# A change to a kernel

A Trainium2 kernel in raw Bass. Each change is traced through the code before it is run; then its result is given, and at the end why.

## The inputs

The reference program's inputs, by name, type and shape:

~~~text
x: float32 [8, 112, 1024]
ctx_4096: float32 [8, 375, 1024]
L0_attn_W_in: float32 [4096, 1024]
L0_attn_conv_w: float32 [2048, 4]
L0_attn_conv_b: float32 [2048]
L0_attn_W_x: float32 [96, 2048]
L0_attn_W_dt: float32 [2048, 64]
L0_attn_b_dt: float32 [2048]
L0_attn_A_log: float32 [2048, 16]
L0_attn_D: float32 [2048]
L0_attn_W_out: float32 [1024, 2048]
L0_ffn_router_weight: float32 [64, 1024]
L0_ffn_router_bias: float32 [64]
L0_ffn_expert_bias: float32 [64, 1024]
~~~

## The kernel

This version passes the check below. Parts that the changes do not touch are left out, as marked.

~~~python
import concourse.bass as bass
from concourse import mybir
from contextlib import ExitStack
F32 = mybir.dt.float32
F32R = mybir.dt.float32r
ALU = mybir.AluOpType
ACT = mybir.ActivationFunctionType
AX = mybir.AxisListType
B, L, H = 8, 112, 1024
DI, NS, R, KC = 2048, 16, 64, 4
SK = 375
E = 64
P = 128
G, GB = 2, 4
GT = GB * L
NI, NK = DI // P, H // P
NQ, QI = 4, 4
QD = QI * P
SSM = R + 2 * NS
SC = SK // 3
LN_EPS, RMS_EPS = 1e-5, 1e-6
LAG = 2
STEPS = NS * GB
SOFT_AT = 10
LOG_EXP = "natural_log_exp_and_others"
def small_jobs():
    order = []
    for g in range(G):
        order += [("ssm", g)]
        if g:
            order += [("y", g - 1, NQ - 1, i) for i in range(QI)]
        order += [("ssm_tokens", g), ("ssm_back", g)]
        order += [("dt", g, 0, i) for i in range(QI)]
        for dq in range(NQ):
            if dq:
                order += [("y", g, dq - 1, i) for i in range(QI)]
            if dq < NQ - 1:
                order += [("dt", g, dq + 1, i) for i in range(QI)]
    order += [("y", G - 1, NQ - 1, i) for i in range(QI)]
    return {what: n for n, what in enumerate(order)}
MISC = small_jobs()
def job_bank(what):
    kind, i = what[0], what[-1]
    return (i + 1) % 2 if kind in ("y", "dt") else {"ssm": 0, "ssm_tokens": 1, "ssm_back": 0}[kind]
EARLY = 4
QUAD_JOBS = 7
STRIDE = STEPS // QUAD_JOBS
def group_jobs():
    jobs = []
    for g, kind in enumerate(("x", "out")):
        n = EARLY
        jobs += [(kind, g, i) for i in range(EARLY)]
        for dq in range(NQ):
            jobs += [(kind, g, n + i) for i in range(QUAD_JOBS - QI)]
            jobs += [("gate", g, QI * dq + i) for i in range(QI)]
            n += QUAD_JOBS - QI
    return jobs
JOBS = group_jobs()
GROUP_JOBS = len(JOBS) // G
def job_of(it, p):
    return it // NQ * GROUP_JOBS + EARLY + it % NQ * QUAD_JOBS + p
def small_after(it, p):
    g, dq = it // NQ, it % NQ
    if p < 2 and dq > 0:
        return [("y", g, dq - 1, 2 * p + i) for i in range(2)]
    if 2 <= p < 4 and dq < NQ - 1:
        return [("dt", g, dq + 1, 2 * (p - 2) + i) for i in range(2)]
    return []
def x_done(it):
    return EARLY + (it + 1) * (QUAD_JOBS - QI)
def weight_use(m):
    return 2 * (m // GROUP_JOBS + 1) + m
def tail_uses():
    order = []
    for g in range(G):
        for what, parts in (("out", 2), ("xT1", 2), ("scores", 1), ("eT", 1), ("pv", 2), ("xT2", 2), ("logits", 1),
                            ("wT", 1), ("mix", 2)):
            order += [(what, b, k) for b in range(GB * g, GB * (g + 1)) for k in range(parts)]
    return order
TAIL = tail_uses()
TAIL_AT = {what: n for n, what in enumerate(TAIL)}
def decoder_layer(nc, x, ctx, ctx_t, w_in, w_out, w_x, w_dt, conv_w, conv_b, b_dt, a_log, d_skip,
                  w_router, b_router, e_bias, out):
    bc_rows = nc.dram_tensor("bc_rows", (G, 2 * NS, GT), F32, kind="Internal").ap()
    with ExitStack() as stack:
        def sb(name, shape, dtype=F32):
            return stack.enter_context(nc.sbuf_tensor(name, shape, dtype))
        def bank(name):
            return stack.enter_context(nc.psum_tensor(name, [P, 512], F32))
        def sem(name):
            return stack.enter_context(nc.semaphore(name))
        xs = sb("xs", [P, G, NI, GT])
        xnT = sb("xnT", [P, NK, B * L])
        c_region = sb("c_region", [P, NS * GT])
        arena = sb("arena", [P, 4 * QI * GT])
        u_region = sb("u_region", [P, 2 * QI * GT])
        gate = sb("gate", [P, QI, GT])
        tmp = sb("tmp", [P, GB * QD])
        h = sb("h", [P, 4, QI, L])
        raw = sb("raw", [P, GT])
        y_side = sb("y_side", [P, 2, GT])
        wr = sb("wr", [P, 2, NK * P])
        wdt = sb("wdt", [R, 2, QD])
        ident = sb("ident", [P, P])
        ssm_t = sb("ssm_t", [SSM, GT])
        b_ring = sb("b_ring", [P, 2, GT])
        nrm = sb("nrm", [L, G, GB, SSM])
        ms = sb("ms", [L, 3, GB])
        stats = sb("stats", [L, GB, 16])
        sm = sb("sm", [L, GB, 16])
        cw = sb("cw", [P, NI, KC])
        cb = sb("cb", [P, NI])
        bdt = sb("bdt", [P, NI])
        dsk = sb("dsk", [P, NI])
        a_neg = sb("a_neg", [P, NI, NS])
        rb = sb("rb", [1, E])
        ones = sb("ones", [1, L])
        eps_ln = sb("eps_ln", [P, 1])
        c_bc = c_region[:, :].rearrange("p (n t) -> p n t", n=NS)
        w_first = arena[:, 0:4 * NK * P].rearrange("p (s n) -> p s n", s=4)
        dt = arena[:, 0:2 * QI * GT].rearrange("p (s i t) -> p s i t", s=2, i=QI)
        decay = arena[:, 2 * QI * GT:].rearrange("p (s b i t) -> p s b i t", s=2, b=GB, i=QI)
        u = u_region[:, :].rearrange("p (s i t) -> p s i t", s=2, i=QI)
        xt0 = [c_region[0:L, s * H:(s + 1) * H] for s in range(4)]
        xn0 = [c_region[0:L, (4 + s) * H:(5 + s) * H] for s in range(3)]
        h_flat = h[:, :, :, :].rearrange("p s i t -> p (s i t)")
        tok = h_flat[0:L, 0:GB * SSM].rearrange("p (b d) -> p b d", b=GB)
        tok_sq = h_flat[0:L, GB * SSM:2 * GB * SSM].rearrange("p (b d) -> p b d", b=GB)
        y_t = tmp[0:L, :].rearrange("p (b d) -> p b d", b=GB)
        lin = tmp[:, 0:QI * GT].rearrange("p (i t) -> p i t", i=QI)
        kT = c_region[:, 0:2 * NK * SK].rearrange("p (s k c) -> p s k c", s=2, k=NK)
        rw = c_region[:, 2 * NK * SK:2 * NK * SK + NK * E].rearrange("p (k e) -> p k e", k=NK)
        kv = arena[0:SC, 0:2 * 3 * H].rearrange("p (s c n) -> p s c n", s=2, c=3)
        xs_free = xs[:, 0, :, :].rearrange("p i t -> p (i t)")
        xt = [xs_free[0:L, s * H:(s + 1) * H] for s in range(GB)]
        xn = [xs_free[0:L, (GB + s) * H:(GB + s + 1) * H] for s in range(GB - 1)] + [tmp[0:L, 0:H]]
        q_b = [u_region[:, s * NK * L:(s + 1) * NK * L].rearrange("p (k t) -> p k t", k=NK) for s in range(GB)]
        gate_flat = gate[:, :, :].rearrange("p i t -> p (i t)")
        e_b = [gate_flat[0:L, s * SK:(s + 1) * SK] for s in range(GB)]
# ... lines 140 to 144 left out
        Y = [bank(f"y{b}") for b in range(GB)]
        BB = bank("b")
        DB = [bank(f"drive{k}") for k in range(2)]
        ACC = bank("acc")
        TB = Y + [ACC, DB[1]]
        OB = [BB, DB[0]]
# ... lines 151 to 226 left out
        TAIL_READ = {"out": (x1_added, 2), "xT1": (q1_ready, 2), "scores": (e_ready, 1), "eT": (eT_ready, 1),
                     "pv": (x2_added, 2), "xT2": (q2_ready, 2), "logits": (er_ready, 1), "wT": (wT_ready, 1),
                     "mix": (mixed, 2)}
        def misc_read(m):
            what = list(MISC)[m]
            it = NQ * what[1] + what[2] if len(what) > 2 else 0
            return {"ssm": lambda: (ssm_rows, 2 * what[1] + 1), "ssm_tokens": lambda: (ssm_chain, 7 * what[1] + 1),
                    "ssm_back": lambda: (ssm_rows, 2 * what[1] + 2), "dt": lambda: (lin_done, QI * it + what[3] + 1),
                    "y": lambda: (y_copied, QI * (it - what[1]) + what[3] + 1) if what[2] < NQ - 1 else
                    (y_skip, QI * it + what[3] + 1)}[what[0]]()
        def acc_read(m):
            kind, g, i = JOBS[m]
            if kind == "gate":
                return gate_raw, QI * NQ * g + i + 1
            if kind == "x":
                return raw_copied, i + 1
            return o_copied, i + 1
        def job_source(m):
            kind, g, i = JOBS[m]
            return {"x": w_in[i, :, :], "gate": w_in[NI + i, :, :], "out": w_out[i, :, :]}[kind]
        block = stack.enter_context(nc.Block())
        @block.sync
        def _(sp):
            def load_x(b):
                sp.dma_start(xt0[b % 4], x[b, :, :]).then_inc(x_in[b % 4], 16)
            def load_first(i):
                sp.dma_start(w_first[:, i % 4, :], w_in[i, :, :]).then_inc(wf_in[i % 4], 16)
            def load_weights(n, source):
                if n >= 2:
                    sp.wait_ge(w_used, n - 1)
                sp.dma_start(wr[:, n % 2, 0:source.shape[1]], source).then_inc(w_in_sem[n % 2], 16)
            def load_job(m):
                load_weights(weight_use(m), job_source(m))
            def load_wdt(it):
                if it >= 2:
                    sp.wait_ge(misc_full, MISC[("dt", (it - 2) // NQ, (it - 2) % NQ, QI - 1)] + 1)
                dq = it % NQ
                sp.dma_start(wdt[:, it % 2, :], w_dt[:, dq * QD:(dq + 1) * QD]).then_inc(wdt_in[it % 2], 16)
            def load_b(state):
                if state >= 2:
                    sp.wait_ge(b_full, state - 1)
                sp.dma_start(b_ring[:, state % 2, :],
                             bc_rows[state // (NQ * NS), state % NS, :].partition_broadcast(P))\
                  .then_inc(b_in[state % 2], 16)
# ... lines 271 to 282 left out
                sp.wait_ge(xn_ready, b - GB + 1)
                load_x(b)
            for i in range(4, NI):
                sp.wait_ge(xf_full, i - 3)
                load_first(i)
            for g in range(G):
                if g:
                    for hf in range(2):
                        load_weights(weight_use(GROUP_JOBS * g) - 2 + hf, w_x[hf, :, :])
                    load_wdt(NQ * g)
                for m in range(2):
                    load_job(GROUP_JOBS * g + m)
                sp.wait_ge(ssm_rows, 2 * g + 2)
                sp.dma_start(bc_rows[g, :, :], ssm_t[R:SSM, :]).then_inc(bc_stored, 16)
                sp.wait_ge(bc_stored, 16 * (g + 1))
                for n in range(2):
                    load_b(g * NQ * NS + n)
                if g:
                    sp.wait_ge(hc_done, NQ * STEPS)
                for k in range(4):
                    part = bc_rows[g, NS + 4 * k:NS + 4 * k + 4, :].rearrange("n t -> (n t)")
                    sp.dma_start(c_region[:, 4 * k * GT:4 * (k + 1) * GT],
                                 part.partition_broadcast(P)).then_inc(c_in[k], 16)
                    load_job(GROUP_JOBS * g + 2 + k)
                for dq in range(NQ):
                    it = NQ * g + dq
                    if dq < NQ - 1:
                        load_wdt(it + 1)
                    for n in range(NS):
                        if dq < NQ - 1 or n < NS - 2:
                            load_b(it * NS + n + 2)
                        for p in range(QUAD_JOBS):
                            if (STRIDE * p + STRIDE + 1) // GB == n and job_of(it, p) + 2 < GROUP_JOBS * (g + 1):
                                load_job(job_of(it, p) + 2)
                    if (STRIDE * QUAD_JOBS + 1) // GB == NS and dq < NQ - 1:
                        load_job(job_of(it, QUAD_JOBS - 1) + 2)
            def load_kT(b):
                if b >= 2:
                    sp.wait_ge(tail_full, TAIL_AT[("scores", b - 2, 0)] + 1)
                sp.dma_start(kT[:, b % 2, :, :], ctx_t[b, :, :, :]).then_inc(t_kT[b % 2], 16)
            def load_kv(b):
                if b >= 2:
                    sp.wait_ge(tail_full, TAIL_AT[("pv", b - 2, 1)] + 1)
                sp.dma_start(kv[:, b % 2, :, :], ctx[b, :, :].rearrange("(c p) n -> p c n", p=SC))\
                  .then_inc(t_kv[b % 2], 16)
            def load_rows(b):
                sp.dma_start(xt[b % GB], x[b, :, :]).then_inc(t_x[b % GB], 16)
            sp.wait_ge(w_used, weight_use(JOBS.index(("out", 1, NI - 1))) + 1)
            for b in range(GB):
                load_rows(b)
            n0 = weight_use(len(JOBS) - 1) + 1
            for j in range(2):
                load_weights(n0 + j, w_out[j, :, :])
            sp.wait_ge(hc_done, 2 * NQ * STEPS)
            sp.dma_start(rw, w_router).then_inc(const_in, 16)
            sp.dma_start(eb[0:E, :], e_bias).then_inc(const_in, 16)
            for b in range(2):
                load_kT(b)
                load_kv(b)
            for j in range(2, 2 * NK):
                load_weights(n0 + j, w_out[j, :, :])
                if j in (5, 9, 11):
                    what, b0 = {5: (load_kT, 2), 9: (load_kv, 2), 11: (load_kT, 4)}[j]
                    what(b0)
                    what(b0 + 1)
            load_kv(4)
            load_kv(5)
            for b in range(GB):
                sp.wait_ge(mixed, 2 * b + 2)
                sp.dma_start(out[b, :, :], xt[b]).then_inc(t_out[b], 16)
            for b in range(GB):
                sp.wait_ge(t_out[b], 16)
                load_rows(GB + b)
            for b in (6, 7):
                load_kT(b)
            for b in (6, 7):
                load_kv(b)
            for b in range(GB, B):
                sp.wait_ge(mixed, 2 * b + 2)
                sp.dma_start(out[b, :, :], xt[b % GB]).then_inc(t_out[b % GB], 16)
            for s in range(GB):
                sp.wait_ge(t_out[s], 32)
        @block.gpsimd
        def _(pool):
            pool.memset(ident[:, :], 0.0).then_inc(ident_ok, 1)
            pool.memset(ones[:, :], 1.0)
            pool.memset(eps_ln[:, :], LN_EPS).then_inc(ident_ok, 1)
            pool.wait_ge(ident_ok, 2)
            pool.affine_select(out=ident[:, :], in_=ident[:, :], compare_op=ALU.not_equal, fill=1.0, base=0,
                               pattern=[[-1, P]], channel_multiplier=1).then_inc(ident_ok, 1)
            pool.wait_ge(xf_full, NI)
            pool.memset(decay[:, :, :, :, 0:1].rearrange("p s b i t -> p (s b i) t"), 0.0).then_inc(zero_cols, 1)
            def dt_times_x(it, i):
                g, dq = it // NQ, it % NQ
                pool.wait_ge(dt_ready, QI * it + i + 1)
                if it >= 2:
                    pool.wait_ge(drive_done, (it - 1) * STEPS)
                pool.tensor_tensor(u[:, it % 2, i, :], dt[:, it % 2, i, :], xs[:, g, QI * dq + i, :],
                                   ALU.mult).then_inc(u_ready, 1)
            def y_gate(it, i):
                g, dq = it // NQ, it % NQ
                pool.wait_ge(y_skip, QI * it + i + 1)
                pool.wait_ge(gate_silu, it + 1)
                col = xs[:, g, QI * dq + i, :]
                pool.tensor_tensor(col, col, gate[:, i, :], ALU.mult).then_inc(y_ready, 1)
            for g in range(G):
                for i in range(QI):
                    dt_times_x(NQ * g, i)
                for dq in range(NQ):
                    it = NQ * g + dq
                    for n in range(NS):
                        if dq == 0 and n % 4 == 0:
                            pool.wait_ge(c_in[n // 4], 16 * (g + 1))
                        for b in range(GB):
                            step = it * STEPS + n * GB + b
                            if dq > 0 and 4 * n + b in (20, 22, 27, 29):
                                y_gate(it - 1, (20, 22, 27, 29).index(4 * n + b))
                            if b % 2 == 0 and dq < NQ - 1 and n >= NS - 2:
                                dt_times_x(it + 1, 2 * (n - NS + 2) + b // 2)
                            pool.wait_ge(scan_done, step + 1)
                            c_n = c_bc[:, n, b * L:(b + 1) * L].unsqueeze(1).to_broadcast([P, QI, L])
                            pool.tensor_tensor(h[:, b, :, :], h[:, b, :, :], c_n, ALU.mult).then_inc(hc_done, 1)
                for i in range(QI):
                    y_gate(NQ * (g + 1) - 1, i)
        @block.scalar
        def _(act):
            def norm_scale(s, count, mv, lv, rs):
                act.wait_ge(mv, count)
                act.activation(stats[:, s, 14:15], stats[:, s, 13:14], ACT.Ln, bias=eps_ln[0:L, :]).then_inc(lv, 1)
                act.wait_ge(lv, count)
                act.activation(stats[:, s, 15:16], stats[:, s, 14:15], ACT.Exp, scale=-0.5).then_inc(rs, 1)
            def conv_start(psum, i, g):
                act.activation(xs[:, g, i, :], psum[:, 0:GT], ACT.Identity,
                               bias=cb[:, i:i + 1], scale=cw[:, i, KC - 1:KC]).then_inc(conv_started, 1)
            def norm_columns(b):
                for half in range(2):
                    act.wait_ge(lnT_full, 2 * b + half + 1)
                    act.copy(xnT[:, 4 * half:4 * half + 4, b * L:(b + 1) * L],
                             Y[2 + half][:, 0:4 * L].rearrange("p (k t) -> p k t", k=4)).then_inc(lnT_used, 1)
            act.preload_act_table_set(LOG_EXP)
            act.wait_ge(ident_ok, 3)
            norm_scale(0, 1, mv_ready, lv_ready, rstd_ready)
            for b in range(GB):
                if b < GB - 1:
                    norm_scale(b + 1, b + 2, mv_ready, lv_ready, rstd_ready)
                norm_columns(b)
            act.wait_ge(const_in, 16 * 6)
            act.activation(a_neg[:, :, :], a_neg[:, :, :], ACT.Exp).then_inc(a_exp, 1)
            for i in range(NI):
                if i < GB:
                    norm_scale(i, GB + i + 1, mv_ready, lv_ready, rstd_ready)
                act.wait_ge(xf_full, i + 1)
                conv_start(Y[i % 2], i, 0)
                if i < GB:
                    norm_columns(GB + i)
                else:
                    done = range(GB) if i == GB else range(i - 1, i)
                    act.wait_ge(conv_chain, 3 * i)
                    part = xs[:, 0, done[0]:i, :]
                    act.activation(part, part, ACT.Silu).then_inc(x_silu, len(done))
            act.wait_ge(conv_chain, 3 * NI)
            part = xs[:, 0, NI - 1, :]
            act.activation(part, part, ACT.Silu).then_inc(x_silu, 1)
            act.preload_act_table_set(LOG_EXP)
            def ssm_norm(g):
                act.wait_ge(misc_full, MISC[("ssm", g)] + 1)
                act.copy(ssm_t[:, :], DB[0][0:SSM, 0:GT]).then_inc(ssm_rows, 1)
                act.wait_ge(ssm_chain, 7 * g + 1)
                act.activation(tok_sq, tok, ACT.Square).then_inc(sq_ready, 1)
                act.wait_ge(ms_ready, g + 1)
                act.activation(ms[:, :, :], ms[:, :, :], ACT.Ln).then_inc(ms_log, 1)
                act.wait_ge(ms_log, g + 1)
                act.activation(ms[:, :, :], ms[:, :, :], ACT.Exp, scale=-0.5).then_inc(rs_ready, 1)
                early(g, 0)
                act.wait_ge(misc_full, MISC[("ssm_back", g)] + 1)
                act.copy(ssm_t[:, :], DB[0][0:SSM, 0:GT]).then_inc(ssm_rows, 1)
            def soft_start(it, i):
                g, dq = it // NQ, it % NQ
                what = ("dt", g, dq, i)
                act.wait_ge(misc_full, MISC[what] + 1)
                act.activation(lin[:, i, :], (ACC if dq else DB[job_bank(what)])[:, 0:GT], ACT.Identity,
                               bias=bdt[:, QI * dq + i:QI * dq + i + 1]).then_inc(lin_done, 1)
            def soft_abs(it, i=slice(None), count=QI):
                act.wait_ge(lin_done, QI * (it + 1))
                if it >= 2:
                    act.wait_ge(u_ready, QI * (it - 1))
                act.activation(dt[:, it % 2, i, :], lin[:, i, :], ACT.Abs).then_inc(abs_done, count)
            def soft_exp_abs(it, i=slice(None), first=0, count=QI):
                d = dt[:, it % 2, i, :]
                act.wait_ge(abs_done, QI * it + first + count)
                act.activation(d, d, ACT.Exp, scale=-1.0).then_inc(soft_exp, count)
            def soft_log(it, i=slice(None), first=0, count=QI):
                d = dt[:, it % 2, i, :]
                act.wait_ge(soft_exp, QI * it + first + count)
                act.activation(d, d, ACT.Ln, bias=1.0).then_inc(soft_done, count)
            def decay_tile(it, n, i):
                state = it * NS + n
                act.wait_ge(dt_ready, QI * it + i + 1)
                if i == 0:
                    if state >= 2:
                        act.wait_ge(scan_done, GB * (state - 1))
                tile = QI * (it % NQ) + i
                a = act.activation(decay[:, state % 2, :, i, 1:L],
                                   dt[:, it % 2, i, :].rearrange("p (b t) -> p b t", b=GB)[:, :, 1:L],
                                   ACT.Exp, scale=a_neg[:, tile, n:n + 1])
                if i == QI - 1:
                    a.then_inc(decay_ready, 1)
            def b_copy(state):
                act.wait_ge(b_in[state % 2], 16 * (state // 2 + 1))
                if state:
                    act.wait_ge(drive_done, GB * state)
                act.copy(BB[:, 0:GT], b_ring[:, state % 2, :]).then_inc(b_full, 1)
            def x_silus(first, last):
                act.wait_ge(conv_chain, 3 * (NI + last))
                part = xs[:, 1, first:last, :]
                act.activation(part, part, ACT.Silu).then_inc(x_silu, last - first)
            def gate_silus(it):
                act.wait_ge(gate_raw, QI * (it + 1))
                act.activation(gate[:, :, :], gate[:, :, :], ACT.Silu).then_inc(gate_silu, 1)
                act.preload_act_table_set(LOG_EXP)
            def y_rows(it):
                act.wait_ge(dt_ready, QI * (it + 1))
                for b in range(GB):
                    act.wait_ge(yT_done, (it + 1) * STEPS - GB + b + 1)
                    act.copy(y_t[:, b, :], Y[b][0:L, :]).then_inc(y_out, 1)
            def projected(m):
                kind, g, i = JOBS[m]
                act.wait_ge(w_used, weight_use(m) + 1)
                if kind == "gate":
                    it = NQ * g + i // QI
                    if it:
                        act.wait_ge(y_ready, QI * it)
                    act.copy(gate[:, i % QI, :], ACC[:, 0:GT]).then_inc(gate_raw, 1)
                elif kind == "x":
# ... lines 517 to 526 left out
            def y_copy(it, i):
                g = it // NQ
                act.wait_ge(misc_full, MISC[("y", g, it % NQ, i)] + 1)
                n = QI * (it - g) + i
                if i >= 2:
                    act.wait_ge(y_skip, QI * it + i - 1)
                elif it:
                    act.wait_ge(y_skip, QI * it)
                act.copy(y_side[:, i % 2, :], ACC[:, 0:GT]).then_inc(y_copied, 1)
            def small_copy(what):
                kind, g, dq, i = what
                (y_copy if kind == "y" else soft_start)(NQ * g + dq, i)
            def from_pe(it, when):
                for p in range(QUAD_JOBS):
                    end = STRIDE * p + STRIDE + 1
                    if end == when:
                        projected(job_of(it, p))
                    for k, what in enumerate(small_after(it, p)):
                        if end + 1 + k == when:
                            small_copy(what)
            def early(g, j):
                projected(GROUP_JOBS * g + j)
            for g in range(G):
# ... lines 550 to 567 left out
                for dq in range(NQ):
                    it = NQ * g + dq
                    for n in range(NS):
                        from_pe(it, n * GB)
                        for i in range(QI):
# ... lines 573 to 576 left out
                            if i == 1:
                                from_pe(it, n * GB + 1)
                        if n == 0 and dq == 0:
                            early(g, 3)
                        if n == 0 and dq > 0:
                            projected(job_of(it - 1, QUAD_JOBS - 1))
                        from_pe(it, n * GB + 2)
                        if n < NS - 1 or dq < NQ - 1:
                            b_copy(it * NS + n + 1)
                        from_pe(it, n * GB + 3)
                        if dq < NQ - 1 and n == SOFT_AT:
                            soft_abs(it + 1)
                        if dq < NQ - 1 and n == SOFT_AT + 1:
                            soft_exp_abs(it + 1)
                        if dq < NQ - 1 and n == SOFT_AT + 2:
                            soft_log(it + 1)
                        if n == 0 and dq > 0:
                            y_rows(it - 1)
                        if n == 3 and dq > 0:
                            gate_silus(it - 1)
                if g == 0:
# ... lines 598 to 602 left out
            def out_columns(ho):
                act.wait_ge(w_used, weight_use(len(JOBS) - 1) + 1 + 2 * (ho + 1))
                act.copy(xnT[:, ho, GT:2 * GT], OB[ho % 2][:, 0:GT]).then_inc(o_cols, 1)
            def columns(what, b, ready):
                for half in range(2):
                    n = TAIL_AT[(what, b, half)]
                    act.wait_ge(tail_full, n + 1)
                    act.copy(q_b[b % GB][:, 4 * half:4 * half + 4, :],
                             TB[n % 6][:, 0:4 * L].rearrange("p (k t) -> p k t", k=4)).then_inc(ready, 1)
# ... lines 612 to 650 left out
        def _(pe):
            def transpose(o, i, last=True, start=True):
                k = i.shape[0]
                return pe.matmul(o, lhsT=i, rhs=ident[0:k, 0:k], start=start, stop=last, is_transpose=True)
            def norm_turn(b):
                pe.wait_ge(xn_ready, b + 1)
                if b:
                    pe.wait_ge(lnT_used, 2 * b)
                for half in range(2):
                    for k in range(4):
                        last = transpose(Y[2 + half][:, k * L:(k + 1) * L],
                                         xn0[b % 3][:, (4 * half + k) * P:(4 * half + k + 1) * P])
                    last.then_inc(lnT_full, 1)
# ... lines 664 to 666 left out
            def small(what):
                m = MISC[what]
                if what[0] in ("y", "dt") and (what[2] < NQ - 1 if what[0] == "y" else what[2] > 0):
                    if what[3] % 2:
                        pe.wait_ge(*misc_read(m - 1))
# ... lines 672 to 675 left out
                    return ACC
                if what == ("ssm", 1) or what[0] == "y" and what[-1] < (1 if what[1] == 0 else 2):
                    pe.wait_ge(scan_done, NQ * (1 if what[0] == "ssm" else what[1] + 1) * STEPS)
                elif m >= 2:
# ... lines 680 to 695 left out
            def ssm_tokens(g):
                bank_ = small(("ssm_tokens", g))
                pe.wait_ge(ssm_rows, 2 * g + 1)
                for b in range(GB):
                    last = transpose(bank_[0:L, b * SSM:(b + 1) * SSM], ssm_t[:, b * L:(b + 1) * L])
                last.then_inc(misc_full, 1)
            def ssm_back(g):
                bank_ = small(("ssm_back", g))
                pe.wait_ge(nrm_ready, g + 1)
                for b in range(GB):
                    last = transpose(bank_[0:SSM, b * L:(b + 1) * L], nrm[:, g, b, :])
                last.then_inc(misc_full, 1)
            def dt_tile(it, i):
                bank_ = small(("dt", it // NQ, it % NQ, i))
                pe.wait_ge(wdt_in[it % 2], 16 * (it // 2 + 1))
                pe.matmul(bank_[:, 0:GT], lhsT=wdt[:, it % 2, i * P:(i + 1) * P], rhs=ssm_t[0:R, :],
                          start=True, stop=True).then_inc(misc_full, 1)
            def y_tile(it, i):
                bank_ = small(("y", it // NQ, it % NQ, i))
                pe.wait_ge(y_out, GB * (it + 1))
                for b in range(GB):
                    last = transpose(bank_[:, b * L:(b + 1) * L], y_t[:, b, i * P:(i + 1) * P])
                last.then_inc(misc_full, 1)
            def sum_states(step):
                it, n, b = step // STEPS, step % STEPS // GB, step % GB
                pe.wait_ge(hc_done, step + 1)
                if n == 0 and it:
                    pe.wait_ge(y_out, GB * (it - 1) + b + 1)
                for i in range(QI):
                    last = transpose(Y[b][0:L, i * P:(i + 1) * P], h[:, b, i, :],
                                     last=(n == NS - 1 and i == QI - 1), start=(n == 0 and i == 0))
                last.then_inc(yT_done, 1)
            def projection(m, k):
# ... lines 729 to 743 left out
            def early(g, j, ks):
                for k in ks:
                    projection(GROUP_JOBS * g + j, k)
# ... lines 747 to 762 left out
            for g in range(G):
# ... lines 764 to 768 left out
                else:
                    for i in range(NI):
                        ssm_product(g, i)
                    for i in range(QI):
                        y_tile(NQ * g - 1, i)
                    pe.wait_ge(y_ready, NQ * QI)
                ssm_tokens(g)
# ... lines 776 to 785 left out
                for dq in range(NQ):
                    it = NQ * g + dq
                    for n in range(NS):
                        for b in range(GB):
# ... lines 790 to 794 left out
                            if k < len(jobs):
                                kind, _, of, i = jobs[k]
                                (y_tile if kind == "y" else dt_tile)(NQ * g + of, i)
                            if p < QUAD_JOBS and k > (1 if jobs else 0):
                                if k == 2 and jobs:
                                    pe.wait_ge(*misc_read(MISC[jobs[-1]]))
                                ks = [k - 1] if not jobs else [k - 2] if k < STRIDE - 1 else [k - 2, k - 1]
# ... lines 802 to 805 left out
            for i in range(QI):
                y_tile(NQ * G - 1, i)
            def output_tile(ho):
                if ho >= 2:
                    pe.wait_ge(o_cols, ho - 1)
                for hf in range(2):
                    n = weight_use(len(JOBS) - 1) + 1 + 2 * ho + hf
                    pe.wait_ge(w_in_sem[n % 2], 16 * (n // 2 + 1))
                    for k in range(8):
                        last = pe.matmul(OB[ho % 2][:, 0:GT], lhsT=wr[:, n % 2, k * P:(k + 1) * P],
                                         rhs=xs[:, 1, 8 * hf + k, :], start=(hf == 0 and k == 0),
                                         stop=(hf == 1 and k == 7))
                    last.then_inc(w_used, 1)
            def tail_bank(what, b, part=0):
                n = TAIL_AT[(what, b, part)]
                if n >= 6:
                    w, bb, k = TAIL[n - 6]
                    read, parts = TAIL_READ[w]
                    pe.wait_ge(read, parts * bb + k + 1)
                return TB[n % 6]
            def turn_rows(what, b, ready):
                pe.wait_ge(ready, b + 1)
                for half in range(2):
                    bank_ = tail_bank(what, b, half)
                    for k in range(4):
                        last = transpose(bank_[:, k * L:(k + 1) * L],
                                         xn[b % GB][:, (4 * half + k) * P:(4 * half + k + 1) * P])
                    last.then_inc(tail_full, 1)
# ... lines 834 to 901 left out
        def _(dve):
            def link(ins, chain, count):
                count[0] += 1
                ins.then_inc(chain, 1)
                dve.wait_ge(chain, count[0])
# ... lines 907 to 909 left out
            def norm_stats(rows, s, ready, chain, count):
                for half in range(2):
                    dve.bn_stats(stats[:, s, 6 * half:6 * half + 6],
                                 rows[:, half * 512:(half + 1) * 512]).then_inc(chain, 1)
                count[0] += 2
                dve.wait_ge(chain, count[0])
                dve.bn_aggr(stats[:, s, 12:14], stats[:, s, 0:12]).then_inc(ready, 1)
            def norm_apply(normed, rows, s, count, rs, ready):
                dve.wait_ge(rs, count)
                dve.tensor_scalar(normed, rows, stats[:, s, 12:13], stats[:, s, 15:16],
                                  ALU.subtract, ALU.mult).then_inc(ready, 1)
            def row_stats(b):
                s = b % 4
                dve.wait_ge(x_in[s], 16 * (b // 4 + 1))
                if b >= 4:
                    dve.wait_ge(xn_ready, b - 3)
                norm_stats(xt0[s], s, mv_ready, ln_chain, ln_count)
            def row_apply(b):
                if b >= 3:
                    dve.wait_ge(lnT_full, 2 * (b - 2))
                norm_apply(xn0[b % 3], xt0[b % 4], b % 4, b + 1, rstd_ready, xn_ready)
            def conv(psum, i, g):
                dve.wait_ge(conv_started, NI * g + i + 1)
                col = xs[:, g, i, :].rearrange("p (b t) -> p b t", b=GB)
                raw = psum[:, 0:GT].rearrange("p (b t) -> p b t", b=GB)
                for back in range(1, KC):
                    ins = dve.scalar_tensor_tensor(col[:, :, back:L], raw[:, :, 0:L - back],
                                                   cw[:, i, KC - 1 - back:KC - back], col[:, :, back:L],
                                                   ALU.mult, ALU.add)
                    link(ins, conv_chain, conv_count)
            row_stats(0)
            for b in range(GB):
                if b < GB - 1:
                    row_stats(b + 1)
                row_apply(b)
            for i in range(NI):
                if i < GB:
                    row_stats(GB + i)
                    row_apply(GB + i)
                conv(Y[i % 2], i, 0)
            dve.wait_ge(a_exp, 1)
            dve.tensor_scalar(a_neg[:, :, :], a_neg[:, :, :], -1.0, None, ALU.mult).then_inc(a_ready, 1)
            def ssm_norm(g):
                count = [7 * g]
                dve.wait_ge(misc_full, MISC[("ssm_tokens", g)] + 1)
                link(dve.tensor_copy(tok, DB[1][0:L, 0:GB * SSM].rearrange("p (b d) -> p b d", b=GB)), ssm_chain, count)
                dve.wait_ge(sq_ready, g + 1)
                parts = ((0, R), (R, R + NS), (R + NS, SSM))
                for k, (a, z) in enumerate(parts):
                    link(dve.reduce_sum(ms[:, k, :], tok_sq[:, :, a:z], AX.X), ssm_chain, count)
                link(dve.tensor_scalar(ms[:, 0, :], ms[:, 0, :], 1.0 / R, RMS_EPS, ALU.mult, ALU.add), ssm_chain, count)
                dve.tensor_scalar(ms[:, 1:3, :], ms[:, 1:3, :], 1.0 / NS, RMS_EPS, ALU.mult, ALU.add)\
                   .then_inc(ms_ready, 1)
                dve.wait_ge(rs_ready, g + 1)
                for k, (a, z) in enumerate(parts):
                    ins = dve.tensor_tensor(nrm[:, g, :, a:z], tok[:, :, a:z],
                                            ms[:, k, :].unsqueeze(2).to_broadcast([L, GB, z - a]), ALU.mult)
                    if k < 2:
                        link(ins, ssm_chain, count)
                ins.then_inc(nrm_ready, 1)
            def soft_add(it, i):
                dve.wait_ge(soft_done, QI * it + i + 1)
                d = dt[:, it % 2, i, :]
                dve.scalar_tensor_tensor(d, lin[:, i, :], 0.0, d, ALU.max, ALU.add).then_inc(dt_ready, 1)
            def y_tile(it, i):
                g, dq = it // NQ, it % NQ
                tile = QI * dq + i
                col = xs[:, g, tile, :]
                if dq < NQ - 1:
                    dve.wait_ge(y_copied, QI * (it - g) + i + 1)
                    y = y_side[:, i % 2, :]
                else:
                    dve.wait_ge(misc_full, MISC[("y", g, dq, i)] + 1)
                    y = DB[job_bank(("y", g, dq, i))][:, 0:GT]
                dve.scalar_tensor_tensor(col, col, dsk[:, tile:tile + 1], y, ALU.mult, ALU.add).then_inc(y_skip, 1)
            def output_add(ho):
                dve.wait_ge(o_copied, 2 * ho + 2)
                col = xnT[:, ho, 0:GT]
                dve.tensor_tensor(col, col, raw[:, :], ALU.add).then_inc(o_added, 1)
            def drive(it, n, b):
                step = it * STEPS + n * GB + b
                if b == 0:
                    dve.wait_ge(b_full, it * NS + n + 1)
                if step >= 2:
                    dve.wait_ge(scan_done, step - 1)
                b_n = BB[:, b * L:(b + 1) * L].unsqueeze(1).to_broadcast([P, QI, L])
                dve.tensor_tensor(DB[b % 2][:, 0:QI * L].rearrange("p (i t) -> p i t", i=QI),
                                  u[:, it % 2, :, b * L:(b + 1) * L], b_n, ALU.mult).then_inc(drive_done, 1)
            def scan(it, n, b):
                step = it * STEPS + n * GB + b
                if b == 0:
                    dve.wait_ge(decay_ready, it * NS + n + 1)
                if step >= 4:
                    dve.wait_ge(yT_done, step - 3)
                dve.wait_ge(drive_done, step + 1)
                dve.tensor_tensor_scan(h[:, b, :, :].rearrange("p i t -> p (i t)"),
                                       decay[:, (it * NS + n) % 2, b, :, :].rearrange("p i t -> p (i t)"),
                                       DB[b % 2][:, 0:QI * L], 0.0, ALU.mult, ALU.add)\
                   .then_inc(scan_done, 1)
            def tap(i, back, g=1):
                if back == 1:
                    dve.wait_ge(conv_started, NI * g + i + 1)
                else:
                    dve.wait_ge(conv_chain, 3 * (NI * g + i) + back - 1)
                col = xs[:, g, i, :].rearrange("p (b t) -> p b t", b=GB)
                before = raw[:, :].rearrange("p (b t) -> p b t", b=GB)
                dve.scalar_tensor_tensor(col[:, :, back:L], before[:, :, 0:L - back],
                                         cw[:, i, KC - 1 - back:KC - back], col[:, :, back:L],
                                         ALU.mult, ALU.add).then_inc(conv_chain, 1)
            def beside(it, pair):
                g = it // NQ
                if it == 0 and 2 <= pair < 2 + KC - 1:
                    tap(EARLY - 1, pair - 1)
                if it == NQ and pair == 2:
                    output_add(EARLY // 2 - 1)
                for p in range(QUAD_JOBS - QI):
                    back = pair - (STRIDE * p + STRIDE + 1) // 2
                    if g == 0 and 1 <= back < KC:
                        tap(x_done(it - 1) + p, back)
                    half = EARLY + it % NQ * (QUAD_JOBS - QI) + p
                    if g == 1 and back == 1 and half % 2:
                        output_add(half // 2)
                if it % NQ and pair in (6, 7, 11, 12):
                    y_tile(it - 1, (6, 7, 11, 12).index(pair))
                if it % NQ < NQ - 1 and 2 * (SOFT_AT + 3) <= pair < 2 * (SOFT_AT + 3) + QI:
                    soft_add(it + 1, pair - 2 * (SOFT_AT + 3))
            dve.wait_ge(zero_cols, 1)
            for g in range(G):
                if g:
                    for i in range(QI):
                        y_tile(NQ * g - 1, i)
                ssm_norm(g)
                if g == 0:
                    for i in range(2):
                        for back in range(1, KC):
                            tap(i, back)
                for i in range(QI):
                    soft_add(NQ * g, i)
                if g == 0:
                    for back in range(1, KC):
                        tap(2, back)
                else:
                    output_add(0)
                for dq in range(NQ):
                    it = NQ * g + dq
                    dve.wait_ge(u_ready, QI * (it + 1))
                    for n in range(NS):
                        for pair in range(2):
                            for b in (2 * pair, 2 * pair + 1):
                                drive(it, n, b)
                            for b in (2 * pair, 2 * pair + 1):
                                scan(it, n, b)
                            beside(it, 2 * n + pair)
            for i in range(QI):
                y_tile(NQ * G - 1, i)
            for g in range(G):
                batches = range(GB * g, GB * (g + 1))
                for b in batches:
                    s = b % GB
                    dve.wait_ge(t_x[s], 16 * (g + 1))
                    for half in range(2):
                        n = TAIL_AT[("out", b, half)]
                        part = xt[s][:, half * 512:(half + 1) * 512]
                        dve.wait_ge(tail_full, n + 1)
                        dve.tensor_tensor(part, part, TB[n % 6][0:L, :], ALU.add).then_inc(x1_added, 1)
                    dve.wait_ge(x1_added, 2 * b + 2)
                    norm_stats(xt[s], s, mv1, tail_chain, tail_count)
                for b in batches:
                    norm_apply(xn[b % GB], xt[b % GB], b % GB, b + 1, rs1, xn1)
                for b in batches:
                    n = TAIL_AT[("scores", b, 0)]
                    dve.wait_ge(tail_full, n + 1)
                    dve.reduce_max(sm[:, b % GB, 0:1], TB[n % 6][0:L, 0:SK], AX.X, negate=True).then_inc(max_ready, 1)
                for b in batches:
                    dve.wait_ge(e_ready, b + 1)
                    link(dve.reciprocal(sm[:, b % GB, 2:3], sm[:, b % GB, 1:2]), tail_chain, tail_count)
                for b in batches:
                    s = b % GB
                    for half in range(2):
                        n = TAIL_AT[("pv", b, half)]
                        part = xt[s][:, half * 512:(half + 1) * 512]
                        dve.wait_ge(tail_full, n + 1)
                        dve.scalar_tensor_tensor(part, TB[n % 6][0:L, :], sm[:, s, 2:3], part,
                                                 ALU.mult, ALU.add).then_inc(x2_added, 1)
                    dve.wait_ge(x2_added, 2 * b + 2)
                    norm_stats(xt[s], s, mv2, tail_chain, tail_count)
                for b in batches:
                    norm_apply(xn[b % GB], xt[b % GB], b % GB, b + 1, rs2, xn2)
                for b in batches:
                    n = TAIL_AT[("logits", b, 0)]
                    dve.wait_ge(tail_full, n + 1)
                    dve.reduce_max(sm[:, b % GB, 3:4], TB[n % 6][0:L, 0:E], AX.X, negate=True).then_inc(rmax_ready, 1)
                for b in batches:
                    s = b % GB
                    dve.wait_ge(er_ready, b + 1)
                    link(dve.max(sm[:, s, 8:16], e_r[s]), tail_chain, tail_count)
                    link(dve.match_replace(rest[s], sm[:, s, 8:16], e_r[s], -1.0), tail_chain, tail_count)
                    link(dve.scalar_tensor_tensor(w_r[s], rest[s], 0.0, e_r[s], ALU.max, ALU.subtract),
                         tail_chain, tail_count)
                    link(dve.reciprocal(sm[:, s, 5:6], sm[:, s, 4:5]), tail_chain, tail_count)
                    dve.tensor_scalar(w_r[s], w_r[s], sm[:, s, 5:6], -1.0, ALU.mult, ALU.mult).then_inc(wr_ready, 1)
                for b in batches:
                    s = b % GB
                    dve.wait_ge(wr_ready, b + 1)
                    dve.reduce_sum(sm[:, s, 6:7], w_r[s], AX.X).then_inc(wsum_ready, 1)
                    dve.wait_ge(wsum_ready, b + 1)
                    dve.scalar_tensor_tensor(xt[s], xn[s], sm[:, s, 6:7], xt[s], ALU.mult, ALU.add)\
                       .then_inc(x3_ready, 1)
                for b in batches:
                    s = b % GB
                    dve.wait_ge(x3_ready, b + 1)
                    for half in range(2):
                        n = TAIL_AT[("mix", b, half)]
                        part = xt[s][:, half * 512:(half + 1) * 512]
                        dve.wait_ge(tail_full, n + 1)
                        dve.tensor_tensor(part, part, TB[n % 6][0:L, :], ALU.add).then_inc(mixed, 1)
def kernel(**inputs):
    import numpy as np
    import concourse.bacc as bacc
    from concourse.bass_utils import run_bass_kernel_spmd
    a = {k: np.asarray(v) for k, v in inputs.items()}
    def tiles(w, rows):
        o, i = w.shape
        return w.reshape(o // rows, rows, i // 1024, 8, P).transpose(0, 2, 4, 3, 1).reshape(-1, P, 8 * rows)
    def channels(v):
        return v.reshape(NI, P, -1).transpose(1, 0, 2)
    arrays = {
        "x": a["x"],
        "ctx": a["ctx_4096"],
        "ctx_t": a["ctx_4096"].reshape(B, SK, NK, P).transpose(0, 3, 2, 1),
        "w_in": tiles(a["L0_attn_W_in"], P),
        "w_out": tiles(a["L0_attn_W_out"], P),
        "w_x": tiles(a["L0_attn_W_x"], SSM),
        "w_dt": a["L0_attn_W_dt"].T,
        "conv_w": channels(a["L0_attn_conv_w"]),
        "conv_b": channels(a["L0_attn_conv_b"])[:, :, 0],
        "b_dt": channels(a["L0_attn_b_dt"])[:, :, 0],
        "a_log": channels(a["L0_attn_A_log"]),
        "d_skip": channels(a["L0_attn_D"])[:, :, 0],
        "w_router": a["L0_ffn_router_weight"].reshape(E, NK, P).transpose(2, 1, 0),
        "b_router": a["L0_ffn_router_bias"].reshape(1, E),
# ... lines 1151 to 1154 left out
    args = [nc.dram_tensor(k, v.shape, F32, kind="ExternalInput").ap() for k, v in arrays.items()]
    args.append(nc.dram_tensor("out", (B, L, H), F32, kind="ExternalOutput").ap())
# ... lines 1157 to 1160 left out
~~~

## The check

Each version is built for the chip and then run in the instruction-level simulator with its race detector on. The run must end, and the outputs must be finite and agree with the reference within bounds. A version can fail by a data race, a semaphore race, a deadlock, NaN or inf, wrong values, a read of memory that it has not written, or a refusal by the build. The simulator fills memory that was never written with NaN and refuses most reads of bytes that still belong to an earlier tile.

## Change 1, to the kernel above

~~~diff
--- before.py
+++ after.py
@@ -21,7 +21,12 @@
 LN_EPS, RMS_EPS = 1e-5, 1e-6
 LAG = 2
 STEPS = NS * GB
-SOFT_AT = 10
+SOFT_AT = 9
+TAP_PAIRS = (1, 2, 4)
+Y_PAIRS = (7, 8, 12, 14)
+Y_STEPS = (20, 24, 28, 33)
+SOFT_PAIRS = (24, 25, 27, 28)
+U_STEPS = (51, 54, 58, 61)
 LOG_EXP = "natural_log_exp_and_others"
 def small_jobs():
     order = []
@@ -395,10 +400,10 @@
                             pool.wait_ge(c_in[n // 4], 16 * (g + 1))
                         for b in range(GB):
                             step = it * STEPS + n * GB + b
-                            if dq > 0 and 4 * n + b in (20, 22, 27, 29):
-                                y_gate(it - 1, (20, 22, 27, 29).index(4 * n + b))
-                            if b % 2 == 0 and dq < NQ - 1 and n >= NS - 2:
-                                dt_times_x(it + 1, 2 * (n - NS + 2) + b // 2)
+                            if dq > 0 and n * GB + b in Y_STEPS:
+                                y_gate(it - 1, Y_STEPS.index(n * GB + b))
+                            if dq < NQ - 1 and n * GB + b in U_STEPS:
+                                dt_times_x(it + 1, U_STEPS.index(n * GB + b))
                             pool.wait_ge(scan_done, step + 1)
                             c_n = c_bc[:, n, b * L:(b + 1) * L].unsqueeze(1).to_broadcast([P, QI, L])
                             pool.tensor_tensor(h[:, b, :, :], h[:, b, :, :], c_n, ALU.mult).then_inc(hc_done, 1)
@@ -1024,15 +1029,15 @@
                     output_add(EARLY // 2 - 1)
                 for p in range(QUAD_JOBS - QI):
                     back = pair - (STRIDE * p + STRIDE + 1) // 2
-                    if g == 0 and 1 <= back < KC:
-                        tap(x_done(it - 1) + p, back)
+                    if g == 0 and back in TAP_PAIRS:
+                        tap(x_done(it - 1) + p, TAP_PAIRS.index(back) + 1)
                     half = EARLY + it % NQ * (QUAD_JOBS - QI) + p
                     if g == 1 and back == 1 and half % 2:
                         output_add(half // 2)
-                if it % NQ and pair in (6, 7, 11, 12):
-                    y_tile(it - 1, (6, 7, 11, 12).index(pair))
-                if it % NQ < NQ - 1 and 2 * (SOFT_AT + 3) <= pair < 2 * (SOFT_AT + 3) + QI:
-                    soft_add(it + 1, pair - 2 * (SOFT_AT + 3))
+                if it % NQ and pair in Y_PAIRS:
+                    y_tile(it - 1, Y_PAIRS.index(pair))
+                if it % NQ < NQ - 1 and pair in SOFT_PAIRS:
+                    soft_add(it + 1, SOFT_PAIRS.index(pair))
             dve.wait_ge(zero_cols, 1)
             for g in range(G):
                 if g:
~~~

### Trace

1. Hunks in order.
 - Constants: `SOFT_AT` goes 10 to 9, and five tuples are added. `SOFT_AT` moves the ScalarE softplus passes over `lin` and `dt`.
 - Pool: `y_gate` moves from steps 20, 22, 27, 29 to 20, 24, 28, 33 (`xs`, `gate`, `y_ready`). `dt_times_x` moves from 56, 58, 60, 62 to 51, 54, 58, 61 (`u`, `dt`, `u_ready`).
 - VectorE `beside`: taps run at `back` 1, 2, 4 instead of 1, 2, 3 (`raw`, `xs`, `conv_chain`). `y_tile` moves from pairs 6, 7, 11, 12 to 7, 8, 12, 14. `soft_add` moves from pairs 26..29 to 24, 25, 27, 28.

2. Constants by hand: `STEPS` = 64, `STRIDE` = 9, job ends 10, 19, 28, 37, 46, 55, 64. A pair covers steps 2·pair and 2·pair+1, and `beside` follows both scans.

3. ScalarE softplus start. `small_after` gives the dt copies for p=2 (end 28, slots 29, 30) and p=3 (end 37, slots 38, 39). At n=9 the loop runs `from_pe(it, n * GB + 3)`, slot 39, and then `n == SOFT_AT` issues `soft_abs(it + 1)`. Its wait `lin_done, QI * (it + 1)` (with the new quarter) needs the copy of slot 39, which stands just ahead in the same queue. With 9 the margin is zero slots, yet the order is right. A start of 8 would have waited on a copy behind it.

4. `soft_abs` overwrites `dt[:, it % 2]` one step group earlier. Earlier readers include Pool, closed by `u_ready, QI * (it - 1)`, and the decays of two quarters back, in ScalarE's own strict FIFO and complete by the `decay_ready` and `scan_done` chain of the current quarter. `lin` shares `tmp` with `y_t`: PE reads `y_t` through y tile 3, whose `misc_full` is awaited in `y_copy` at slot 21, before slot 29 writes `lin`. At the other end `y_rows` waits `dt_ready, QI * (it + 1)` before writing over `lin`.

5. Softplus passes: abs n=9, exp n=10, log n=11, each with its count wait. First `soft_add` is at pair 24, n=12. Could ScalarE be stuck ahead of the log at n=11? `b_copy` of state 12 waits `drive_done` 48, steps 0..47, that is through pair 23. The decay look-ahead is in lines left out; a decay of state 13 would wait `scan_done` 48, also pair 23. Both precede pair 24. The distance between log at n and first add at pair 2(n+1) is as it was (12 and 26), so the unseen look-ahead meets the same relation. No cycle follows.

6. `soft_add` indices: pairs 24, 25, 27, 28 give i=0..3 in order, each waiting `soft_done` and incrementing `dt_ready` once. Four adds for `dq < NQ - 1`, as before. All end before pair 29, the old last place, so decays of the next quarter wait no longer than before.

7. Pool `dt_times_x`. At step 51, i=0 waits `dt_ready` for pair 24, scans 48, 49. Scan 49 waits `yT_done` 46, thus `hc_done` 46, which Pool gave long before. Step 54, i=1: pair 25, scans 50, 51, needing `yT_done` 48. Step 58, i=2: pair 27, scan 55, needing `yT_done` 52. Step 61, i=3: pair 28, scan 57, needing 54. Pool has finished steps 0..50, 0..53, 0..57, 0..60 respectively, so each wait is met. The write to `u[:, it % 2]` is kept behind the old reads by `drive_done, (it - 1) * STEPS`. `u_ready` still counts four per quarter before the next quarter's `u_ready, QI * (it + 1)`. Steps 51 and 61 are odd; the new test has no even-b guard, so none is dropped.

8. `y_tile` and `y_copy`. Copies of the previous quarter stand at slots 11, 12, 20, 21. VectorE pair 7 (steps 14, 15) waits copy 0, pair 8 copy 1. `y_copy` 2 at slot 20 waits `y_skip` for i=0 (pair 7); `y_copy` 3 at 21 waits i=1 (pair 8). Pair 12 takes copy 2, pair 14 copy 3. VectorE reaches pair 8 (scan 17) with state 4 supplied at n≤4. `y_side` reuse is closed by `y_skip, QI * it + i - 1`, and across quarters by `y_skip, QI * it`. PE waits on `y_copied` for ACC; the `y_skip` wait of that copy reaches back only to pair 8, needing `yT_done` 14, behind PE's place near step 20.

9. `y_gate`: step 20 needs pair 7, step 24 pair 8, step 28 pair 12 (scan 25, `yT_done` 22), step 33 pair 14 (scan 29, `yT_done` 26). Pool has supplied all of them. `gate_silu` comes at n=3 on ScalarE. Next, can the gate copy at slot 37 overwrite `gate` too soon, now that the last gate multiply is at 33? `projected` shows `act.wait_ge(y_ready, QI * it)`, which closes the overwrite. For a hang: Pool's place 33 needs scans through 32, state 8; its `b_copy` was at n=7 and its decays at n≤8, both before slot 37. It progresses.

10. Taps. Starts 5, 9, 14 put them at pairs 6, 7, 9; 10, 11, 13; 15, 16, 18. They never interleave, and tile 3 of the early set ends at pair 4. `TAP_PAIRS.index(back) + 1` is 1, 2, 3, so the `conv_chain` waits keep their values and each tile still adds three.

11. Is `raw` still free when ScalarE refills it? The refill at slot 19 follows `b_copy` of state 5, which waits `drive_done` 20. Formerly the third tap was at pair 8, ahead of drives 18, 19; now it is at pair 9, behind them. Likewise the refill at slot 28 follows `drive_done` 28, while the third tap moved from pair 12 to 13. So the drive count no longer covers this reuse, and a `conv_chain` wait in the x branch of `projected` can. That branch is left out (lines 517 to 526). Several printed reuse sites carry their own wait (`x_silus` on `conv_chain`, `y_copy` on `y_skip`, gate on `y_ready`), but this one cannot be read.

12. If that wait exists, does it hang? Slot 19 needs pair 9, scan 19, state 4: `b_full` and decays already issued. Slot 28 needs pair 13, scan 27, state 6: issued. Slot 10 needs pair 18 of the previous quarter. All lie behind ScalarE's place.

13. VectorE neighbours: the Trainium skill's VectorE page warns that the DRAIN does not make a same-engine read-after-write safe. Successive taps on one `xs` column wait on `conv_chain`, and `soft_add` and `y_tile` touch other buffers or other `xs` columns than their neighbours. Operands and start partitions are unchanged.

14. Weighing: no printed line yields a fault. The riskiest access is the later third tap's read of `raw` against the refill at slots 19 and 28, which rests on the unseen x branch; a missing wait there would be a data race. Of the printed accesses the tightest is `soft_abs` at n=9, closed by the slot 39 copy ahead of it and the `lin_done` wait. The forecast is a pass.

Verdict before the run: it passes the check (chance of passing: 86 in 100).

### Result

The version passed the check.

## Why change 1 passed

A near version deadlocked:

~~~text
DeadlockException: Deadlock detected!
simulate(): machine quiescent with 10 timeline(s) still parked — deadlock:
  Core 0: ACT waits for DVE, DVE waits for PE, PE waits for ACT.
  Core 0: ACT is stuck at I-2365 (TensorCopy, kernel.py:540): y_skip (Sem160) is 1 and must be >= 2. DVE I-9677 (TensorScalarPtr, kernel.py:989) would add 1, but comes 3 instructions after I-9672, where DVE is stuck; 30 more instructions would add to it.
  Core 0: DVE is stuck at I-9672 (EventSemaphore, just before kernel.py:1010): yT_done (Sem156) is 83 and must be >= 84. PE I-5178 (Matmult, kernel.py:659) would add 1, but comes 5 instructions after I-5172, where PE is stuck; 428 more instructions would add to it.
[cut]
~~~

From that version to this one:

~~~diff
--- before.py
+++ after.py
@@ -24,6 +24,6 @@
 SOFT_AT = 9
 TAP_PAIRS = (1, 2, 4)
-Y_PAIRS = (8, 11, 14, 16)
-Y_STEPS = (20, 25, 31, 35)
+Y_PAIRS = (7, 8, 12, 14)
+Y_STEPS = (20, 24, 28, 33)
 SOFT_PAIRS = (24, 25, 27, 28)
 U_STEPS = (51, 54, 58, 61)
~~~

The place that decides between the two versions is the `ACC` copy in `y_copy`. Copy 3 of the previous quarter stands at ScalarE slot 21 and waits `act.wait_ge(y_skip, QI * it + i - 1)`, so VectorE must already have run `y_tile` for i=1. PE likely waits for that copy at `pe.wait_ge(*misc_read(MISC[jobs[-1]]))` before it transposes further states. The message does not print PE's wait.

The near version shows the limit. ACT sits at `y_skip` 1, needing 2, which is `y_copy(0, 3)`. DVE sits at `yT_done` 83, needing 84. `dve.wait_ge(yT_done, step - 3)` gives step 87, quarter 1's step 23, the second scan of pair 11. With `Y_PAIRS = (8, 11, 14, 16)` the second `y_tile` comes only after that scan, 3 instructions on. PE must transpose step 83 first, and it waits for ACT: a cycle.

With `Y_PAIRS = (7, 8, 12, 14)` that tile follows scan 81, which needs only `yT_done` 78, and PE stood at 83. The deciding rule comes from the code and the message: the second `y_tile` must precede any scan needing a transpose that PE places behind the `ACC` copy. Pair 10 would be the last such place (scan 85 needs 82; not run).

On a chip. No chip run of this version is shown, and a pass in the simulator leaves that open.

The trace in hindsight. The forecast was right. Step 8 decided it: copy 3 at slot 21 needs i=1 at pair 8, scan 17 needs `yT_done` 14, and PE is near step 20. The near run bears out that margin, with PE stopped at 83, quarter step 19. One point in step 4 is wrong: the `dt_ready` wait in `y_rows` does not close the reuse of `lin`. The call is `y_rows(it - 1)`, so it waits for `dt_ready` of only `QI * it`, a count reached before the `soft_add(it, i)` calls that last read `lin`. Of the printed waits, one that covers those adds is `act.wait_ge(dt_ready, QI * it + i + 1)` in `decay_tile`, on the same ScalarE queue; the lines that place those calls are left out. The verdict is not affected. Step 11 could not read the x branch of `projected`, and the verdict there rested partly on unseen lines. The pass settles that doubt: the race detector found the later third tap and the refill of `raw` ordered, though the ordering line is not printed. Step 5 left the decay look-ahead unseen, and the pass shows no cycle through it.

To carry over. When work on one queue is moved later between scans, find the engine that waits for it and the PE wait behind that. Then check that the `yT_done` count needed by the scan just ahead of the new place is already reached where PE stops.
